# Mixture of experts with a shared expert, followed by a GRU layer

A Trainium2 kernel in raw Bass, and a series of changes to it. Each change is traced through the code, then its result is given.

The kernel runs a top-2 mixture of experts with one shared expert over tiles of 128 rows, then scans a GRU over the result. The sync engine issues most loads and stores, Pool clears and reorders buffers, the tensor engine transposes and multiplies, and the scalar and vector engines share the evacuation of PSUM: even groups of `GROUPS` go to the scalar engine through `tr_act`, odd groups to the vector engine through `tr_dve`. Each operand of the up products is split into a high and a low part, and three products are summed. Buffers are reused heavily: `xs`, `xproj`, `y_out` and `lgT[0]` are views of `gru_raw`, and the raw expert weights lie in the late tiles of `x_all` and `xT_all`. Order between engines, and between most dependent instructions of one engine, comes from hand-counted semaphores.

## The inputs

The reference program's inputs, by name, type and shape:

~~~text
x: float32 [8, 512, 256]
cond_1024: float32 [8, 256]
L0_cond_router_W: float32 [512, 8]
L0_cond_router_bias: float32 [8]
L0_cond_w1: float32 [256, 512]
L0_cond_w3: float32 [256, 512]
L0_cond_w2: float32 [512, 256]
L0_cond_W1e: float32 [8, 256, 256]
L0_cond_W2e: float32 [8, 256, 256]
L1_cond_Wxz: float32 [256, 256]
L1_cond_bxz: float32 [256]
L1_cond_Whz: float32 [256, 256]
L1_cond_bhz: float32 [256]
L1_cond_Wxr: float32 [256, 256]
L1_cond_bxr: float32 [256]
L1_cond_Whr: float32 [256, 256]
L1_cond_bhr: float32 [256]
L1_cond_Wxh: float32 [256, 256]
L1_cond_bxh: float32 [256]
L1_cond_Whh: float32 [256, 256]
L1_cond_bhh: float32 [256]
L1_cond_Whq: float32 [256, 256]
L1_cond_bhq: float32 [256]
~~~

## The kernel

This version passes the check below. Parts that the changes do not touch are left out, as marked.

~~~python
import concourse.bass as bass
from concourse import mybir
from contextlib import ExitStack
def moe_then_gru(nc, x, cond, router_w, router_b, w1, w3, w2, we1, we2,
                 wxz, bxz, whz, bhz, wxr, bxr, whr, bhr, wxh, bxh, whh, bhh, whq, bhq, out):
    F32 = mybir.dt.float32
    F32R = mybir.dt.float32r
    ALU = mybir.AluOpType
    ACT = mybir.ActivationFunctionType
    AX = mybir.AxisListType
    B, T, C = x.shape
    P = 128
    TS = P // B
    NT = T // TS
    KC = C // P
    HS = w1.shape[1]
    NE = we1.shape[0]
    HE = we1.shape[2]
    NSH = HS // P
    NUP = NSH + NE
    NDN = 1 + NE
    NG = 4
    GW = C // NG
    Q = 32
    NI = GW // Q
    GATES = 3
    RW = GATES * GW
    PAIR = 2 * P
    HRING = 3
    TOP_K = 2
    SHARE = 1.0 / (1 + TOP_K)
    HALF = TS // 2
    ctx = ExitStack()
    with ctx:
        def sb(name, shape, dtype=F32):
            return ctx.enter_context(nc.sbuf_tensor(name, shape, dtype))
        def sem(name):
            return ctx.enter_context(nc.semaphore(name))
# ... lines 39 to 55 left out
        we2_sb = sb("we2_sb", [P, NE, HE // P, C])
        wxT = sb("wxT", [P, KC, NG, RW])
        whT = sb("whT", [P, GATES, NI, C])
        wqT = sb("wqT", [P, NI, C])
        bias_rows = sb("bias_rows", [P, NG, RW])
        bias_q = sb("bias_q", [P, C])
        ident = sb("ident", [P, P])
        zeros = sb("zeros", [P, P])
        rank = sb("rank", [P, NE])
        logits = sb("logits", [P, NT, NE])
        rbase = sb("rbase", [P, NE])
        score = sb("score", [P, NT, NE])
        sel = sb("sel", [P, NT, NE])
        hit = sb("hit", [P, NT, NE])
        first = sb("first", [P, NT, NE])
        mask = sb("mask", [P, NT, NE])
        gates_all = sb("gates_all", [P, NT, NE])
        best = sb("best", [P, NT])
        den = sb("den", [P, NT])
        rden = sb("rden", [P, NT])
        okay = sb("okay", [P, NT])
        gelu_of_zero = sb("gelu_of_zero", [P, 1])
        hid = sb("hid", [P, NSH, PAIR])
        hid_e = sb("hid_e", [P, HRING, HE // P, PAIR])
        x_high = sb("x_high", [P, 2, 2, KC, P], F32R)
        x_low = sb("x_low", [P, 2, 2, KC, P], F32R)
        x1T = sb("x1T", [P, 2, KC, P])
        late_x = x_all[:, NT // 2:, :].rearrange("p n c -> p (n c)")
        we1_raw = late_x.rearrange("p (e k h) -> p e k h", e=NE, k=KC)
        first_sig = x_all[:, NT // 2 - 4:NT // 2, :].rearrange("p n c -> p (n c)").rearrange("p (u t) -> p u t", u=NSH)
        late_xT = xT_all[:, NT // 2:, :, :].rearrange("p n k t -> p (n k t)")
        w1_raw, w3_raw = (late_xT[:, KC * HS * (2 + i):KC * HS * (3 + i)].rearrange("p (k h) -> p k h", k=KC) for i in range(2))
        bias_h = late_xT[:, 0:NG * RW].rearrange("p (j c) -> p j c", j=NG)
        spent = gru_raw[:, :, :, :].rearrange("p r o c -> p (r o c)")
        xs = spent[:, 0:TS * RW].rearrange("p (t c) -> p t c", t=TS)
        spent = spent[:, TS * RW:]
        later_sig = spent[:, 0:NSH * PAIR].rearrange("p (u t) -> p u t", u=NSH)
        spent = spent[:, NSH * PAIR:]
        xproj = spent[:, 0:NG * RW].rearrange("p (j c) -> p j c", j=NG)
        y_bias, y_out = (spent[:, NG * RW + i * C:NG * RW + (i + 1) * C] for i in range(2))
        yst = spent[:, NG * RW + 2 * C:NG * RW + 3 * C].rearrange("p (i t) -> p i t", i=NI)
        h0_rows = sb("h0_rows", [P, NI, Q])
        t_r = sb("t_r", [P, NI, Q])
        t_z = sb("t_z", [P, NI, Q])
# ... lines 100 to 107 left out
        r_bank = ctx.enter_context(nc.psum_tensor("r_bank", [P, 512], F32))
        zc_bank = ctx.enter_context(nc.psum_tensor("zc_bank", [P, 512], F32))
        up_ps = [ctx.enter_context(nc.psum_tensor(f"up_ps{i}", [P, 512], F32)) for i in range(2)]
        dn_ps = [ctx.enter_context(nc.psum_tensor(f"dn_ps{i}", [P, 512], F32)) for i in range(2)]
        misc = ctx.enter_context(nc.psum_tensor("misc", [P, 512], F32))
        aux = ctx.enter_context(nc.psum_tensor("aux", [P, 512], F32))
        r_ps, z_ps, c_ps = r_bank[:, 0:GW], zc_bank[:, 0:GW], zc_bank[:, GW:2 * GW]
        tr_ps = lg_ps = [r_bank, zc_bank]
        by_token = nc.dram_tensor("gate_inputs_by_token", [P, NG, RW], F32, kind="Internal").ap()
        ld_x = [sem(f"ld_x{i}") for i in range(3)]
        ld_router = sem("ld_router")
        ld_h0 = sem("ld_h0")
        ld_gru = sem("ld_gru")
        ld_bias = sem("ld_bias")
        ld_w13 = sem("ld_w13")
        ld_w2 = sem("ld_w2")
        ld_we1 = sem("ld_we1")
        ld_we2 = sem("ld_we2")
        ident0 = sem("ident0")
        ident_ready = sem("ident_ready")
        consts_ready = sem("consts_ready")
        ordered_done = sem("ordered_done")
        tr_done = sem("tr_done")
        tr_act = sem("tr_act")
        tr_dve = sem("tr_dve")
        rw_zeroed = sem("rw_zeroed")
        rw_ready = sem("rw_ready")
        lg_done = sem("lg_done")
        lgT_ready = [sem(f"lgT_ready{h}") for h in range(2)]
        logits_done = sem("logits_done")
        logits_ready = sem("logits_ready")
        warmed = sem("warmed")
        gelu_loaded = sem("gelu_loaded")
        score_ready = sem("score_ready")
        gates_ready = sem("gates_ready")
        dve_setup = sem("dve_setup")
        bias_ready = sem("bias_ready")
        up_done = sem("up_done")
        sig_done = sem("sig_done")
        silu_done = sem("silu_done")
        shared_ready = sem("shared_ready")
        gelu_ready = sem("gelu_ready")
        dn_done = sem("dn_done")
        acc_done = sem("acc_done")
        x1T_done = sem("x1T_done")
        x1T_ready = sem("x1T_ready")
        xp_done = sem("xp_done")
        xp_ready = sem("xp_ready")
# ... lines 156 to 186 left out
        XG = NT * KC // 4
        TG = NT // (2 * NG)
        EARLY = 4
        LATE_X = NT // 2 - 4
        WEIGHTS = [(0, "x", 0), (2, "x", 1), (4, "x", 2), (1, "h", 0), (3, "h", 1), (5, "h", 2), (6, "q", 0)]
        WSCALE = {"x": [1.0, 1.0, 1.0], "h": [1.0, 1.0, 0.5], "q": [1.0]}
        HEAD_TR = [("x", 0), ("x", 1), ("cond", 0)]
        ROUND_TR = [[], [("w", 0), ("w", 1)], [("w", 2), ("w", 3)], [("w", 4), ("x", 2), ("x", 3)],
                    [("w", 5), ("x", 4), ("x", 5), ("x", 6)], [("w", 6), ("x", 7), ("x", 8), ("x", 9)],
                    [("x", 10), ("x", 11), ("x", 12)], [("x", 13), ("x", 14), ("x", 15)]]
        GROUPS = HEAD_TR + sum(ROUND_TR, [])
        NTR = len(GROUPS)
        assert NTR == XG + 1 + len(WEIGHTS)
        WEIGHTS_DONE = GROUPS.index(("w", len(WEIGHTS) - 1)) + 1
# ... lines 201 to 203 left out
        LDR, LDG = 16 * 3, 16 * 7
        LDB = 16 * (2 * GATES + 1)
        COLS = [slice(i * GW, (i + 1) * GW) for i in range(GATES)]
        def evacuate(m):
            kind, i = GROUPS[m]
            src = tr_ps[m % 2]
            if kind == "x":
                return xT_all[:, 2 * i:2 * i + 2, :, :].rearrange("p n k t -> p (n k t)"), src[:, 0:512], 1.0
            if kind == "cond":
                return condT[:, :, :].rearrange("p k t -> p (k t)"), src[:, 0:C], 1.0
            _, part, gate = WEIGHTS[i]
            s = WSCALE[part][gate]
            if part == "x":
                return wxT[:, :, :, COLS[gate]], src[:, 0:KC * C].rearrange("p (k j n) -> p k j n", k=KC, j=NG), s
            if part == "h":
                return whT[:, gate, :, :].rearrange("p k c -> p (k c)"), src[:, 0:KC * C], s
            return wqT[:, :, :].rearrange("p k c -> p (k c)"), src[:, 0:KC * C], s
        def sig(p):
            return first_sig if p == 0 else later_sig
        lgT = [spent[:, NG * RW:NG * RW + 2 * C], x1T[:, :, :, :].rearrange("p n k t -> p (n k t)")]
        UNITS = [~0, ~1, ~2, ~3] + list(range(NE))
        NGR = 1 + NE
        UP_MM = 2 * KC * 3
        SPAN = 2 * TS
        FIRST_STEP = 5
        NPAIR = NT // 2
# ... lines 230 to 237 left out
        def in_slots(kind, i, tile, count):
            return [(kind, i, tile, part) for part in range(count)]
        def down_slots(g, tile):
            return in_slots("down", g, tile, NSH if g == 0 else HE // P)
        def proj_slots(tile):
            return [slot for q in range(GATES) for slot in in_slots("proj", q, tile, KC)]
        REST = [None] * 2
        SLOTS = [*down_slots(NE, -2), *down_slots(NE, -1), ("x1", 0, -2, 0), ("x1", 0, -1, 0), *proj_slots(-2),
# ... lines 246 to 261 left out
        def turn(t, g):
            return 2 * (NGR * (t // 2) + g) + t % 2
        def place_of(n, s):
            sp = s + TS * ((n + 1) % 2)
            return (n + 1) // 2 + (sp >= FIRST_STEP), (sp - FIRST_STEP) % SPAN
        def stages(n):
            return 0 <= n < NT, 0 <= n + 1 < NT, 0 <= n - 1 < NT
        def xp_bank(q):
            return aux if q == 1 else misc
        def x1_bank(t):
            return misc if t % 2 == 0 else aux
        def iterations(body):
            for n in range(NT + 1):
                body(n, *stages(n))
        block = ctx.enter_context(nc.Block())
        @block.sync
        def _(sp):
            def load_x(i, tiles):
                for n in range(tiles.start, tiles.stop):
                    sp.dma_start(x_all[:, n, :], x[:, n * TS:(n + 1) * TS, :]).then_inc(ld_x[i], 16)
            def load_gru(r):
                sp.dma_start(raw[r][:, :, :], gru_w[r].rearrange("(o p) c -> p o c", p=P)).then_inc(ld_gru, 16)
            load_x(0, slice(0, EARLY))
            sp.dma_start(w1_raw, w1.rearrange("(k p) h -> p k h", p=P)).then_inc(ld_w13, 16)
            sp.dma_start(w3_raw, w3.rearrange("(k p) h -> p k h", p=P)).then_inc(ld_w13, 16)
            sp.dma_start(we1_raw, we1.rearrange("e (k p) h -> p e k h", p=P)).then_inc(ld_we1, 16)
            sp.wait_ge(consts_ready, 1)
            for j in range(NG):
                sp.dma_start(h0_rows[Q * j:Q * j + B, :, :], cond[:, GW * j:GW * (j + 1)].rearrange("b (i q) -> b i q", i=NI)).then_inc(ld_h0, 16)
            for r, _, _ in WEIGHTS:
                load_gru(r)
            sp.dma_start(w2_sb[:, :, :], w2.rearrange("(k p) c -> p k c", p=P)).then_inc(ld_w2, 16)
            sp.dma_start(we2_sb[:, :, :, :], we2.rearrange("e (k p) c -> p e k c", p=P)).then_inc(ld_we2, 16)
            for gate in range(GATES):
                for dst, src in ((bias_rows, gate_bx[gate]), (bias_h, gate_bh[gate])):
                    sp.dma_start(dst[:, :, COLS[gate]], src.rearrange("(a j n) -> a j n", a=1, j=NG)
                                 .to_broadcast([P, NG, GW])).then_inc(ld_bias, 16)
            sp.dma_start(bias_q[:, :], bhq.rearrange("(a c) -> a c", a=1).to_broadcast([P, C])).then_inc(ld_bias, 16)
            load_x(1, slice(EARLY, LATE_X))
            sp.wait_ge(shared_ready, NSH)
            sp.wait_ge(we1_split, NE)
            load_x(2, slice(LATE_X, NT))
            def gate_rows(half, done):
                for j in range(NG):
                    src = by_token[:, j, :].rearrange("(b t) c -> b t c", b=B)[:, half * HALF:(half + 1) * HALF, :]
                    sp.dma_start(xs[Q * j:Q * j + B, half * HALF:(half + 1) * HALF, :], src).then_inc(done, 16)
            sp.wait_ge(xp_ready, GATES)
            sp.dma_start(by_token, xproj[:, :, :]).then_inc(xp_stored, 16)
            sp.wait_ge(xp_stored, 16)
            sp.wait_ge(xs_zeroed, 1)
            gate_rows(0, xs_first)
            gate_rows(1, xs_second)
            def body(n, scan, proj, outs):
                if proj:
                    t = n + 1
                    sp.wait_ge(xp_ready, GATES * (t + 1))
                    sp.wait_ge(xs_second, 16 * NG * t)
                    sp.dma_start(by_token, xproj[:, :, :]).then_inc(xp_stored, 16)
                    sp.wait_ge(xp_stored, 16 * (t + 1))
                    sp.wait_ge(seeded_zc, TS * n + HALF)
                    gate_rows(0, xs_first)
                if outs:
                    sp.wait_ge(y_ready, n)
                    sp.dma_start(out[:, (n - 1) * TS:n * TS, :], y_out[:, :]).then_inc(out_stored, 16)
                if proj:
                    sp.wait_ge(seeded_zc, TS * (n + 1))
                    gate_rows(1, xs_second)
            iterations(body)
            sp.wait_ge(out_stored, 16 * NT)
        @block.gpsimd
        def _(pool):
            pool.memset(h0_rows[:, :, :], 0.0).then_inc(ident0, 1)
            pool.memset(ident[:, :], 0.0).then_inc(ident0, 1)
            pool.wait_ge(ident0, 2)
            pool.affine_select(out=ident[:, :], in_=ident[:, :], compare_op=ALU.not_equal, fill=1.0, base=0,
                               pattern=[[-1, P]], channel_multiplier=1).then_inc(ident_ready, 1)
            for e in range(NE):
                pool.memset(rank[:, e:e + 1], float(NE - e)).then_inc(ident0, 1)
            pool.memset(zeros[:, :], 0.0).then_inc(ident0, 1)
            pool.memset(factors[:, :, :, :], 0.0).then_inc(ident0, 1)
            pool.wait_ge(ident0, 2 + NE + 2)
            pool.drain().then_inc(consts_ready, 1)
            pool.wait_ge(ld_gru, LDG)
            for r, w in ordered.items():
                for o in range(KC):
                    pool.tensor_copy(w[:, o, :].rearrange("p (i j c) -> p i j c", i=NI, j=NG),
                                     raw[r][:, o, :].rearrange("p (j i c) -> p i j c", j=NG, i=NI)).then_inc(ordered_done, 1)
            pool.wait_ge(tr_done, WEIGHTS_DONE)
            pool.memset(xs, 0.0).then_inc(xs_zeroed, 1)
        @block.scalar
        def _(act):
            act.dma_start(rw_sb[:, :, :], router_w.rearrange("(k p) e -> p k e", p=P)).then_inc(ld_router, 16)
            act.dma_start(cond_tok[:, :], cond.rearrange("b (a c) -> b a c", a=1).to_broadcast([B, TS, C])).then_inc(ld_router, 16)
            act.dma_start(rbias[:, :], router_b.rearrange("(a e) -> a e", a=1).to_broadcast([P, NE])).then_inc(ld_router, 16)
            def take(m):
                if GROUPS[m] == ("x", XG // 2):
                    act.wait_ge(bias_ready, GATES)
                act.wait_ge(tr_done, m + 1)
                dst, src, s = evacuate(m)
                act.activation(dst, src, ACT.Copy, scale=s).then_inc(tr_act, 1)
            def take_round(e):
                for m in range(sum((len(r) for r in ROUND_TR[:e]), len(HEAD_TR)), sum((len(r) for r in ROUND_TR[:e + 1]), len(HEAD_TR))):
                    if m % 2 == 0:
                        take(m)
            def sigmoid(i, tiles):
                act.wait_ge(logits_ready, i + 1)
                act.activation(score[:, tiles, :], logits[:, tiles, :], ACT.Sigmoid).then_inc(score_ready, 1)
            def consume_up(p, place):
                u, ps = UNITS[place], up_ps[place % 2]
                act.wait_ge(up_done, len(UNITS) * p + place + 1)
                if u < 0:
                    act.activation(sig(p)[:, ~u, :], ps[:, 0:PAIR], ACT.Tanh, scale=0.5).then_inc(sig_done, 1)
                else:
                    if u >= HRING:
                        act.wait_ge(dn_done, turn(2 * p + 1, u - HRING + 1) + 1)
                    elif p > 0:
                        act.wait_ge(dn_done, turn(2 * p - 1, (u - NE) % HRING + NE - HRING + 1) + 1)
                    act.activation(hid_e[:, u % HRING, :, :].rearrange("p k t -> p (k t)"), ps[:, 0:2 * PAIR], ACT.Gelu)\
                       .then_inc(gelu_ready, 1)
            def split_x(p):
                if p > 1:
                    act.wait_ge(up_done, len(UNITS) * (p - 1))
                elif p == 0:
                    act.wait_ge(tr_act, 1)
                else:
                    act.wait_ge(tr_dve, 1)
                act.activation(x_high[:, p % 2, :, :, :].rearrange("p n k t -> p (n k t)"),
                               xT_all[:, 2 * p:2 * p + 2, :, :].rearrange("p n k t -> p (n k t)"), ACT.Copy).then_inc(x_high_ready, 1)
            def split_w13():
                act.wait_ge(ld_w13, 32)
                for raw_w, high in ((w1_raw, w1_high), (w3_raw, w3_high)):
                    act.activation(high[:, :, :], raw_w, ACT.Copy).then_inc(w13_high_ready, 1)
            def split_we1(e):
                act.wait_ge(ld_we1, 16)
                act.activation(we1_high[:, e, :, :], we1_raw[:, e, :, :], ACT.Copy).then_inc(we1_high_ready, 1)
            def seed_r(n, s):
                if (n, s) == (0, 0):
                    act.wait_ge(bits_set, 2)
                else:
                    act.wait_ge(tr_ready, NI * (TS * n + s))
                act.activation(r_ps, xs[:, s, 0:GW], ACT.Copy).then_inc(seeded_r, 1)
            def seed_zc(n, s):
                if (n, s) == (0, 0):
                    act.wait_ge(bits_set, 2)
                else:
                    act.wait_ge(th_ready, NI * (TS * n + s))
                act.activation(zc_bank[:, 0:2 * GW], xs[:, s, GW:RW], ACT.Copy).then_inc(seeded_zc, 1)
            def keep_states(t):
                act.wait_ge(hT_ready, NI * (TS * (t + 1) + 1))
                if t > 0:
                    act.wait_ge(y_done, t)
                act.activation(yst[:, :, :].rearrange("p i (b t) -> p i b t", b=B),
                               hist[:, :, :, :, 1].rearrange("p t i b -> p i b t"), ACT.Copy).then_inc(yst_ready, 1)
            def copy_x1T(t):
                act.wait_ge(x1T_done, t + 1)
                act.activation(x1T[:, t % 2, :, :].rearrange("p k t -> p (k t)"), x1_bank(t)[:, 0:C], ACT.Copy).then_inc(x1T_ready, 1)
            take(0)
            split_x(0)
            take(2)
            split_w13()
            sigmoid(0, slice(0, EARLY))
            consume_up(0, 0)
            consume_up(0, 1)
            split_we1(0)
            consume_up(0, 2)
            split_we1(1)
            consume_up(0, 3)
            for e in range(2, NE):
                split_we1(e)
            for e in range(NE):
                consume_up(0, NSH + e)
                take_round(e)
                if e == NE - 2:
                    split_x(1)
            act.wait_ge(lg_done, 1)
            act.activation(lgT[0], lg_ps[0][:, :], ACT.Copy).then_inc(lgT_ready[0], 1)
            copy_x1T(0)
            copy_x1T(1)
            sigmoid(1, slice(EARLY, NT))
            act.wait_ge(consts_ready, 1)
            act.activation(gelu_of_zero[:, :], zeros[:, 0:1], ACT.Gelu).then_inc(gelu_loaded, 1)
            for place in range(NSH):
                consume_up(1, place)
            act.wait_ge(xs_first, 16 * NG)
            seed_r(0, 0)
            seed_zc(0, 0)
            def body(n, scan, proj, outs):
                for s in range(TS):
                    p, r = place_of(n, s)
                    last = s + 1 == TS
                    after = (n, s + 1) if scan and not last else (n + 1, 0) if proj and last else None
                    if scan:
                        for i in range(NI):
                            if i == 0:
                                act.wait_ge(r_done, TS * n + s + 1)
                            act.activation(t_r[:, i, :], r_ps[:, i * Q:(i + 1) * Q], ACT.Tanh, scale=0.5).then_inc(tr_ready, 1)
                        act.wait_ge(z_done, TS * n + s + 1)
                        act.activation(t_z[:, :, :].rearrange("p i q -> p (i q)"), z_ps, ACT.Tanh, scale=0.5).then_inc(tz_ready, 1)
                    if after:
                        if s + 1 == HALF:
                            act.wait_ge(xs_second, 16 * NG * (n + 1))
                        if last:
                            act.wait_ge(xs_first, 16 * NG * (n + 2))
                        seed_r(*after)
                    if scan:
                        act.wait_ge(tz_ready, TS * n + s + 1)
                        act.activation(a_row[:, :, :], t_z[:, :, :], ACT.Copy, bias=0.5, scale=-0.5).then_inc(a_ready, 1)
                    if outs and s == 0:
                        keep_states(n - 1)
# ... lines 471 to 486 left out
        def _(dve):
            chain = [0]
            def link(ins):
                chain[0] += 1
                ins.then_inc(dve_setup, 1)
                dve.wait_ge(dve_setup, chain[0])
            dve.memset(rw_wide[:, :, :], 0.0).then_inc(rw_zeroed, 1)
            def over_tiles(a, tiles):
                return a.rearrange("p (a e) -> p a e", a=1).to_broadcast([P, tiles.stop - tiles.start, NE])
            def over_experts(a):
                return a.rearrange("p (n a) -> p n a", a=1).to_broadcast([P, a.shape[-1], NE])
            def take(m):
                dve.wait_ge(tr_done, m + 1)
                dst, src, s = evacuate(m)
                dve.tensor_scalar(dst, src, s, None, ALU.mult).then_inc(tr_dve, 1)
            def take_round(e):
                for m in range(sum((len(r) for r in ROUND_TR[:e]), len(HEAD_TR)), sum((len(r) for r in ROUND_TR[:e + 1]), len(HEAD_TR))):
                    if m % 2 == 1:
                        take(m)
            def add_base(i, tiles):
                dve.wait_ge(logits_done, i + 1)
                dve.tensor_tensor(logits[:, tiles, :], misc[:, tiles.start * NE:tiles.stop * NE].rearrange("p (n e) -> p n e", e=NE),
                                  over_tiles(rbase[:, :], tiles), ALU.add).then_inc(logits_ready, 1)
            def score_tiles(tiles):
                dve.wait_ge(consts_ready, 1)
                dve.wait_ge(score_ready, 1 if tiles.start == 0 else 2)
                link(dve.tensor_tensor(sel[:, tiles, :], score[:, tiles, :], over_tiles(rbias[:, :], tiles), ALU.add))
            def find_best(tiles):
                return [lambda: link(dve.tensor_reduce(best[:, tiles], sel[:, tiles, :], AX.X, ALU.max)),
                        lambda: link(dve.tensor_tensor(hit[:, tiles, :], sel[:, tiles, :], over_experts(best[:, tiles]), ALU.is_equal)),
                        lambda: link(dve.tensor_tensor(hit[:, tiles, :], hit[:, tiles, :], over_tiles(rank[:, :], tiles), ALU.mult)),
                        lambda: link(dve.tensor_reduce(best[:, tiles], hit[:, tiles, :], AX.X, ALU.max)),
                        lambda: link(dve.tensor_tensor(first[:, tiles, :], hit[:, tiles, :], over_experts(best[:, tiles]), ALU.is_equal))]
            def route(tiles):
                def no_first():
                    link(dve.scalar_tensor_tensor(sel[:, tiles, :], first[:, tiles, :], -1e30, sel[:, tiles, :], ALU.mult, ALU.add))
                def shares():
                    link(dve.scalar_tensor_tensor(rden[:, tiles], rden[:, tiles], SHARE, okay[:, tiles], ALU.mult, ALU.mult))
                def gates():
                    dve.tensor_tensor(gates_all[:, tiles, :], score[:, tiles, :], mask[:, tiles, :], ALU.add).then_inc(gates_ready, 1)
# ... lines 527 to 537 left out
            def gate_biases():
                dve.wait_ge(ld_bias, LDB)
                for gate in range(GATES):
                    dve.tensor_tensor(bias_rows[:, :, COLS[gate]], bias_rows[:, :, COLS[gate]], bias_h[:, :, COLS[gate]], ALU.add).then_inc(bias_ready, 1)
            def shared_silu(p, u):
                dve.wait_ge(sig_done, NSH * p + u + 1)
                dve.scalar_tensor_tensor(sig(p)[:, u, :], sig(p)[:, u, :], 1.0, up_ps[u % 2][:, 0:PAIR], ALU.add, ALU.mult)\
                   .then_inc(silu_done, 1)
            def shared_hidden(p, u):
                dve.wait_ge(silu_done, NSH * p + u + 1)
                dve.tensor_tensor(hid[:, u, :], sig(p)[:, u, :], up_ps[u % 2][:, PAIR:2 * PAIR], ALU.mult).then_inc(shared_ready, 1)
            def split_x(p):
                dve.wait_ge(x_high_ready, p + 1)
                if p > 1:
                    dve.wait_ge(up_done, len(UNITS) * (p - 1))
                dve.tensor_tensor(x_low[:, p % 2, :, :, :].rearrange("p n k t -> p (n k t)"),
                                  xT_all[:, 2 * p:2 * p + 2, :, :].rearrange("p n k t -> p (n k t)"),
                                  x_high[:, p % 2, :, :, :].rearrange("p n k t -> p (n k t)").bitcast(F32), ALU.subtract)\
                   .then_inc(x_split, 1)
            def split_w13():
                for i, (low, raw_w, high) in enumerate(((w1_low, w1_raw, w1_high), (w3_low, w3_raw, w3_high))):
                    dve.wait_ge(w13_high_ready, i + 1)
                    dve.tensor_tensor(low[:, :, :], raw_w, high[:, :, :].bitcast(F32), ALU.subtract).then_inc(w13_split, 1)
            def split_we1(e):
                dve.wait_ge(we1_high_ready, e + 1)
                dve.tensor_tensor(we1_low[:, e, :, :], we1_raw[:, e, :, :], we1_high[:, e, :, :].bitcast(F32), ALU.subtract)\
                   .then_inc(we1_split, 1)
            def accumulate(t, g):
                dve.wait_ge(dn_done, turn(t, g) + 1)
                if g > 0:
                    dve.wait_ge(acc_done, turn(t, g - 1) + 1)
                if g == 1 and t in (0, EARLY):
                    dve.wait_ge(gates_ready, 1 if t == 0 else 2)
                dve.scalar_tensor_tensor(x_all[:, t, :], dn_ps[t % 2][:, 0:C],
                                         0.5 * SHARE if g == 0 else gates_all[:, t, g - 1:g],
                                         x_all[:, t, :], ALU.mult, ALU.add).then_inc(acc_done, 1)
            def add_bias(t, q):
                dve.wait_ge(xp_done, GATES * t + q + 1)
                if q == 0:
                    if t == 0:
                        dve.wait_ge(bias_ready, GATES)
                    else:
                        dve.wait_ge(xp_stored, 16 * t)
                cols = slice(q * C, (q + 1) * C)
                dve.tensor_tensor(xproj[:, :, :].rearrange("p j c -> p (j c)")[:, cols], xp_bank(q)[:, 0:C],
                                  bias_rows[:, :, :].rearrange("p j c -> p (j c)")[:, cols], ALU.add).then_inc(xp_ready, 1)
            def finish_out(t):
                dve.wait_ge(y_done, t + 1)
                if t > 0:
                    dve.wait_ge(y_ready, t)
                dve.tensor_tensor(y_bias[:, :], aux[:, 0:C], bias_q[:, :], ALU.add).then_inc(y_bias_done, 1)
            def add_x1(t):
                dve.wait_ge(y_bias_done, t + 1)
                if t > 0:
                    dve.wait_ge(out_stored, 16 * t)
                dve.tensor_tensor(y_out[:, :], y_bias[:, :], x_all[:, t, :], ALU.add).then_inc(y_ready, 1)
            def shared(p, u):
                shared_silu(p, u)
                shared_hidden(p, u)
# ... lines 597 to 619 left out
            for op in route(slice(0, EARLY)):
                op()
            dve.wait_ge(ld_h0, 16 * NG)
            link(dve.transpose(h0T[:, :, :].rearrange("p i q -> p (i q)"), h0_rows[:, :, :].rearrange("p i q -> p (i q)")))
            for i in range(NI):
                dve.tensor_copy(hist[:, TS - 1, i, :, 1], h0T[:, i, 0:B]).then_inc(hT_ready, 1)
            for e in range(2, NE):
                take_round(e)
                accumulate(0, e - 1)
                accumulate(1, e - 1)
                if e == 3:
                    gate_biases()
                if e == NE - 2:
                    split_x(1)
            dve.wait_ge(lg_done, 2)
            dve.tensor_copy(lgT[1], lg_ps[1][:, :]).then_inc(lgT_ready[1], 1)
            accumulate(0, NE - 1)
            accumulate(1, NE - 1)
            add_base(1, slice(EARLY, NT))
            accumulate(0, NE)
            accumulate(1, NE)
            for q in range(GATES):
                add_bias(0, q)
            for u in range(NSH):
                shared(1, u)
            add_bias(1, 0)
            add_bias(1, 1)
            ROUTE1 = dict(enumerate(route(slice(EARLY, NT)), 2))
            def body(n, scan, proj, outs):
                for s in range(TS):
                    old = hist[:, (s - 1) % TS, :, :, 1]
# ... lines 651 to 693 left out
        def _(pe):
            pe.wait_ge(ident_ready, 1)
            pe.wait_ge(consts_ready, 1)
            def warm(count):
                for _ in range(count):
                    pe.matmul(aux[:, 0:P], zeros[:, :], zeros[:, :], start=True, stop=True).then_inc(warmed, 1)
            def transposes(m):
                kind, i = GROUPS[m]
                if m >= 2:
                    pe.wait_ge(tr_act if m % 2 == 0 else tr_dve, m // 2)
                if kind == "x":
                    part, begin = (0, 0) if 2 * i < EARLY else (1, EARLY) if 2 * i < LATE_X else (2, LATE_X)
                    pe.wait_ge(ld_x[part], 16 * ((EARLY, LATE_X, NT)[part] - begin))
                    blocks = [x_all[:, 2 * i + n, k * P:(k + 1) * P] for n in range(2) for k in range(KC)]
                elif kind == "cond":
                    pe.wait_ge(ld_router, LDR)
                    blocks = [cond_tok[:, k * P:(k + 1) * P] for k in range(KC)]
                else:
                    r, part, _ = WEIGHTS[i]
                    if part == "x":
                        pe.wait_ge(ld_gru, LDG)
                    else:
                        pe.wait_ge(ordered_done, KC * (list(ordered).index(r) + 1))
                    w = raw[r] if part == "x" else ordered[r]
                    blocks = [w[:, o, k * P:(k + 1) * P] for k in range(KC) for o in range(KC)]
                for at, blk in enumerate(blocks):
                    last = pe.transpose(tr_ps[m % 2][:, at * P:(at + 1) * P], blk, ident[:, :])
                last.then_inc(tr_done, 1)
            def early_logits():
                pe.wait_ge(tr_act, 2)
                pe.wait_ge(tr_dve, 1)
                for i in range(EARLY):
                    for k in range(KC):
                        pe.matmul(misc[:, i * NE:(i + 1) * NE], xT_all[:, i, k, :], rw_sb[:, k, :], start=(k == 0), stop=(k == KC - 1))
                for k in range(KC):
                    last = pe.matmul(misc[:, NT * NE:(NT + 1) * NE], condT[:, k, :], rw_sb[:, KC + k, :], start=(k == 0), stop=(k == KC - 1))
                last.then_inc(logits_done, 1)
            def late_logits():
                pe.wait_ge(rw_ready, KC)
                pe.wait_ge(tr_act, (NTR + 1) // 2)
                pe.wait_ge(tr_dve, NTR // 2)
                for h in range(2):
                    for k in range(KC):
                        for j in range(NG):
                            first_tile = (h * NG + j) * TG
                            last = pe.matmul(lg_ps[h][Q * j:Q * (j + 1), :], rw_wide[:, k, :],
                                             xT_all[:, first_tile:first_tile + TG, k, :],
                                             start=(k == 0), stop=(k == KC - 1), tile_position=(0, Q * j), skip_group_check=True)
                    last.then_inc(lg_done, 1)
            def logits_by_token():
                pe.wait_ge(logits_ready, 1)
                for h in range(2):
                    pe.wait_ge(lgT_ready[h], 1)
                    for i in range(TG):
                        last = pe.matmul(misc[:, 0:NT * NE].rearrange("p (h j i e) -> p h i j e", h=2, j=NG, i=TG)[:, h, i, :, :],
                                         lgT[h][:, i * P:(i + 1) * P],
                                         ident[:, :].rearrange("p (j q) -> p j q", j=NG)[:, :, 0:NE], start=True, stop=True)
                last.then_inc(logits_done, 1)
            def set_bits():
                for ps in (r_bank, zc_bank):
                    pe.matmul(ps[:, 0:2 * GW], zeros[:, :], zeros[:, 0:2 * GW], start=True, stop=True).then_inc(bits_set, 1)
            def product(ps, col, cols, lhsT, rhs, first, last):
                for j in reversed(range(NG)):
                    done = pe.matmul(ps[Q * j:Q * (j + 1), col:col + cols], lhsT[:, Q * j:Q * (j + 1)], rhs,
                                     start=first, stop=last, tile_position=(0, Q * j), skip_group_check=True)
                return done
            def up(p, m):
                place, half, k, product3 = m // UP_MM, m % UP_MM // (3 * KC), m % (3 * KC) // 3, m % 3
                u = UNITS[place]
                if m % UP_MM == 0:
# ... lines 764 to 769 left out
                    if place < 2:
                        if p > 0:
                            pe.wait_ge(gelu_ready, NE * p - 1 + place)
                    elif place < 2 + NSH:
                        pe.wait_ge(shared_ready, NSH * p + place - 1)
                    else:
                        pe.wait_ge(gelu_ready, NE * p + place - NSH - 1)
                low_w, low_x = product3 == 2, product3 == 1
                if u < 0:
                    w = ((w1_low if low_w else w1_high) if half == 0 else (w3_low if low_w else w3_high))[:, k, ~u * P:(~u + 1) * P]
                else:
                    w = (we1_low if low_w else we1_high)[:, u, k, half * P:(half + 1) * P]
                done = pe.matmul(up_ps[place % 2][:, half * PAIR:(half + 1) * PAIR], w, (x_low if low_x else x_high)[:, p % 2, :, k, :],
                                 start=(m % UP_MM == 0), stop=(m % (3 * KC) == 3 * KC - 1), skip_group_check=True)
                if m % UP_MM == UP_MM - 1:
                    done.then_inc(up_done, 1)
            def down(t, g, k):
# ... lines 787 to 794 left out
                if g == 0:
                    if t % 2 == 0:
                        pe.wait_ge(shared_ready, NSH * (t // 2) + k + 1)
                    lhsT, w, chunks = hid[:, k, cols], w2_sb[:, k, :], NSH
                else:
                    if t % 2 == 0 and k == 0:
                        pe.wait_ge(gelu_ready, NE * (t // 2) + g)
# ... lines 802 to 805 left out
            def transpose_x1(t):
                pe.wait_ge(acc_done, turn(t, NGR - 1) + 1)
                if t < 2:
                    pe.wait_ge(logits_ready, 2)
                elif t % 2 == 0:
                    pe.wait_ge(xp_ready, GATES * t)
                elif t > 3:
                    pe.wait_ge(y_bias_done, t - 3)
                for k in range(KC):
                    done = product(x1_bank(t), k * P, P, x_all[:, t, k * P:(k + 1) * P], ident[:, :], k == 0, True)
                done.then_inc(x1T_done, 1)
# ... lines 817 to 830 left out
            def output(t, i):
                if i == 0:
                    pe.wait_ge(yst_ready, t + 1)
                    if t + 2 < NT:
                        pe.wait_ge(xp_ready, GATES * (t + 2) + 2)
                    elif t > 0:
                        pe.wait_ge(y_bias_done, t)
                done = product(aux, 0, C, yst[:, i, :], wqT[:, i, :], i == 0, i == NI - 1)
                if i == NI - 1:
                    done.then_inc(y_done, 1)
            def fill_up(p, r, scan):
                if 0 <= p < NPAIR:
                    for m in GAP1[r]:
                        up(p, m)
                elif scan and p >= NPAIR:
                    keep_busy()
            def fill_rest(n, p, r, scan):
# ... lines 848 to 863 left out
            def gate_product(ps, gate, lhsT, k):
                for j in reversed(range(NG)):
                    done = pe.matmul(ps[Q * j:Q * j + B, :], lhsT[:, k, :], whT[:, gate, k, j * GW:(j + 1) * GW], start=False,
                                     stop=(k == NI - 1), tile_position=(0, Q * j), skip_group_check=True)
                return done
            def keep_busy():
                pe.wait_ge(gelu_ready, NE * NPAIR - 1)
                product(up_ps[0], 0, PAIR, zeros, w2_sb[:, 0, 0:PAIR], True, True).then_inc(kept_busy, 1)
            def unit(p, place):
                for m in range(UP_MM * place, UP_MM * (place + 1)):
                    up(p, m)
            def whole_down(t, g):
                for k in range(NSH if g == 0 else HE // P):
                    down(t, g, k)
# ... lines 878 to 935 left out
_INS = ['x', 'cond_1024', 'L0_cond_router_W', 'L0_cond_router_bias', 'L0_cond_w1', 'L0_cond_w3', 'L0_cond_w2',
# ... lines 937 to 939 left out
def kernel(**inputs):
# ... lines 941 to 945 left out
    for name in _INS:
        a = np.ascontiguousarray(inputs[name])
        arrays[f"in_{name}"] = a
        args.append(nc.dram_tensor(f"in_{name}", a.shape, mybir.dt.from_np(a.dtype), kind="ExternalInput").ap())
    args.append(nc.dram_tensor("out_0", arrays["in_x"].shape, mybir.dt.float32, kind="ExternalOutput").ap())
# ... lines 951 to 954 left out
~~~

## The check

Each version is built for the chip and then run in the instruction-level simulator with its race detector on. The run must end, and the outputs must be finite and agree with the reference within bounds. A version can fail by a data race (a PSUM bank conflict among them), a semaphore race, a deadlock, NaN or inf, wrong values, a read of memory that it has not written, or a refusal by the build. The simulator fills memory that was never written with NaN and refuses most reads of bytes that still belong to an earlier tile.

## Change 1, to the kernel above

~~~diff
--- before.py
+++ after.py
@@ -74,7 +74,6 @@
         den = sb("den", [P, NT])
         rden = sb("rden", [P, NT])
         okay = sb("okay", [P, NT])
-        gelu_of_zero = sb("gelu_of_zero", [P, 1])
         hid = sb("hid", [P, NSH, PAIR])
         hid_e = sb("hid_e", [P, HRING, HE // P, PAIR])
         x_high = sb("x_high", [P, 2, 2, KC, P], F32R)
@@ -137,7 +136,6 @@
         logits_done = sem("logits_done")
         logits_ready = sem("logits_ready")
         warmed = sem("warmed")
-        gelu_loaded = sem("gelu_loaded")
         score_ready = sem("score_ready")
         gates_ready = sem("gates_ready")
         dve_setup = sem("dve_setup")
@@ -285,9 +283,6 @@
             sp.dma_start(w1_raw, w1.rearrange("(k p) h -> p k h", p=P)).then_inc(ld_w13, 16)
             sp.dma_start(w3_raw, w3.rearrange("(k p) h -> p k h", p=P)).then_inc(ld_w13, 16)
             sp.dma_start(we1_raw, we1.rearrange("e (k p) h -> p e k h", p=P)).then_inc(ld_we1, 16)
-            sp.wait_ge(consts_ready, 1)
-            for j in range(NG):
-                sp.dma_start(h0_rows[Q * j:Q * j + B, :, :], cond[:, GW * j:GW * (j + 1)].rearrange("b (i q) -> b i q", i=NI)).then_inc(ld_h0, 16)
             for r, _, _ in WEIGHTS:
                 load_gru(r)
             sp.dma_start(w2_sb[:, :, :], w2.rearrange("(k p) c -> p k c", p=P)).then_inc(ld_w2, 16)
@@ -301,6 +296,9 @@
             sp.wait_ge(shared_ready, NSH)
             sp.wait_ge(we1_split, NE)
             load_x(2, slice(LATE_X, NT))
+            sp.wait_ge(consts_ready, 1)
+            for j in range(NG):
+                sp.dma_start(h0_rows[Q * j:Q * j + B, :, :], cond[:, GW * j:GW * (j + 1)].rearrange("b (i q) -> b i q", i=NI)).then_inc(ld_h0, 16)
             def gate_rows(half, done):
                 for j in range(NG):
                     src = by_token[:, j, :].rearrange("(b t) c -> b t c", b=B)[:, half * HALF:(half + 1) * HALF, :]
@@ -438,8 +436,6 @@
             copy_x1T(0)
             copy_x1T(1)
             sigmoid(1, slice(EARLY, NT))
-            act.wait_ge(consts_ready, 1)
-            act.activation(gelu_of_zero[:, :], zeros[:, 0:1], ACT.Gelu).then_inc(gelu_loaded, 1)
             for place in range(NSH):
                 consume_up(1, place)
             act.wait_ge(xs_first, 16 * NG)
~~~

The change drops the `gelu_of_zero` activation with its buffer, its `gelu_loaded` semaphore and its `consts_ready` wait, and issues the `h0_rows` loads after `load_x(2, ...)`. Two things are to be checked: whether the `shared_ready` and `we1_split` counts now ahead of those loads are reached without passing the vector engine's `ld_h0` wait, and whether no remaining scalar-engine instruction depends on the removed `consts_ready` wait.

The sync engine now waits for `shared_ready` at `NSH` = 4 and `we1_split` at `NE` = 8, issues `load_x(2, ...)`, then four `h0_rows` loads adding 4 × 16 = 64 to `ld_h0`. In the vector program `take_round(4)` takes group 13, `("x", 6)`. Its tiles 12 and 13 start at `LATE_X` = 12, so their transposes wait for `load_x(2, ...)`, which the kernel already held behind those two counts. All twelve vector increments must therefore precede `take_round(4)`. From the `ld_h0` wait to that call stand the transpose, the `hT_ready` copies, takes, `accumulate` and `gate_biases`, and none increments either count. Both are reached ahead of the `ld_h0` wait, so no circle forms.

`consts_ready` follows Pool's writes of `h0_rows`, `ident`, `rank`, `zeros` and `factors`. The scalar engine's first compute instruction is in `take(0)`, behind `act.wait_ge(tr_done, m + 1)`. `tr_done` counts groups of transposes, and the tensor program passes `pe.wait_ge(consts_ready, 1)` before any of them. Every later scalar instruction is thus ordered after those writes without the removed wait.

Verdict: it passes the check.

Result: the version passed the check.

## Change 2, on top of change 1

~~~diff
--- before.py
+++ after.py
@@ -132,7 +132,7 @@
         rw_zeroed = sem("rw_zeroed")
         rw_ready = sem("rw_ready")
         lg_done = sem("lg_done")
-        lgT_ready = [sem(f"lgT_ready{h}") for h in range(2)]
+        lgT_ready = sem("lgT_ready")
         logits_done = sem("logits_done")
         logits_ready = sem("logits_ready")
         warmed = sem("warmed")
@@ -432,7 +432,7 @@
                 if e == NE - 2:
                     split_x(1)
             act.wait_ge(lg_done, 1)
-            act.activation(lgT[0], lg_ps[0][:, :], ACT.Copy).then_inc(lgT_ready[0], 1)
+            act.activation(lgT[0], lg_ps[0][:, :], ACT.Copy).then_inc(lgT_ready, 1)
             copy_x1T(0)
             copy_x1T(1)
             sigmoid(1, slice(EARLY, NT))
@@ -628,7 +628,7 @@
                 if e == NE - 2:
                     split_x(1)
             dve.wait_ge(lg_done, 2)
-            dve.tensor_copy(lgT[1], lg_ps[1][:, :]).then_inc(lgT_ready[1], 1)
+            dve.tensor_copy(lgT[1], lg_ps[1][:, :]).then_inc(lgT_ready, 1)
             accumulate(0, NE - 1)
             accumulate(1, NE - 1)
             add_base(1, slice(EARLY, NT))
@@ -739,7 +739,7 @@
             def logits_by_token():
                 pe.wait_ge(logits_ready, 1)
                 for h in range(2):
-                    pe.wait_ge(lgT_ready[h], 1)
+                    pe.wait_ge(lgT_ready, h + 1)
                     for i in range(TG):
                         last = pe.matmul(misc[:, 0:NT * NE].rearrange("p (h j i e) -> p h i j e", h=2, j=NG, i=TG)[:, h, i, :, :],
                                          lgT[h][:, i * P:(i + 1) * P],
~~~

The change replaces the two `lgT_ready` semaphores with one that both the scalar and vector copies increment, and `logits_by_token` waits for `h + 1`. Two things are to be checked: whether a count of 1 in `lgT_ready` always means that the scalar engine's write of `lgT[0]` has finished, and whether a count of 2 means that `lgT[1]` is complete before its matmuls read it.

`late_logits` increments `lg_done` once for each half. The scalar engine waits for `lg_done` at 1, copies `lg_ps[0]` into `lgT[0]` and adds 1 to `lgT_ready`. The vector engine waits for `lg_done` at 2, copies `lg_ps[1]` into `lgT[1]` and adds 1 to the same semaphore. Neither copy waits for the other, and the tensor engine issues both halves of `late_logits` without a wait between them.

Once `lg_done` is 2, both copies may run, on engines with separate queues. If the vector copy completes first, it takes `lgT_ready` from 0 to 1. Then `pe.wait_ge(lgT_ready, h + 1)` with `h` = 0 passes, and the matmuls read `lgT[0]`, a view of `gru_raw` that the scalar engine has not finished writing. A count of 1 names no writer, so the wait is a semaphore race.

For `h` = 1 the wait asks for 2. There are exactly two increments, one on each copy, so 2 does mean that `lgT[1]` is complete. The fault is at the first wait alone.

Verdict: it fails with a semaphore race.

Result: the version failed with a semaphore race.

~~~text
SemaphoreRace: PE (I-21118) waits for semaphore $121 lgT_ready >= 1, which can be met by Activation (I-737) (incremented it to 1) and also by DVE (I-8815) (incremented it to 2): on hardware the wait may pass after either.
~~~

## Change 3, to the kernel above

~~~diff
--- before.py
+++ after.py
@@ -438,8 +438,6 @@
             copy_x1T(0)
             copy_x1T(1)
             sigmoid(1, slice(EARLY, NT))
-            act.wait_ge(consts_ready, 1)
-            act.activation(gelu_of_zero[:, :], zeros[:, 0:1], ACT.Gelu).then_inc(gelu_loaded, 1)
             for place in range(NSH):
                 consume_up(1, place)
             act.wait_ge(xs_first, 16 * NG)
~~~

The change removes the scalar engine's one-column Gelu into `gelu_of_zero` and the `consts_ready` wait before it, leaving the buffer and `gelu_loaded` declared. Two things are to be checked: whether no instruction on any engine waits for `gelu_loaded` or reads `gelu_of_zero`, and whether every later scalar-engine access to what `consts_ready` guards is ordered by another wait.

The removed activation reads `zeros[:, 0:1]`, writes the one column `gelu_of_zero` and adds 1 to `gelu_loaded`; both names are printed at their declarations and in this instruction. The expert Gelus in `consume_up` read `ps[:, 0:2 * PAIR]`, write `hid_e` and increment `gelu_ready`. The tensor engine's `up`, `down` and `keep_busy` wait on `gelu_ready`, so their counts, such as `NE * (t // 2) + g`, are untouched. The removed Gelu is not needed to set up the function either: the Trainium skill, page "ScalarE: Activation LUTs", says that the compiler back end places a table load before every activation that needs one.

`consts_ready` follows Pool's writes of `h0_rows`, `ident`, `rank`, `zeros` and `factors`. The scalar engine's first compute instruction, in `take(0)`, waits for `tr_done` at 1. That increment is attached to a transpose, and the tensor program passes `pe.wait_ge(consts_ready, 1)` before its first transpose. All scalar work after `take(0)` is therefore already ordered behind those Pool writes, and the deleted wait added no order.

Verdict: it passes the check.

Result: the version passed the check.
